# A change to a kernel

A Trainium2 kernel in raw Bass. Each change is traced through the code before it is run; then its result is given, and at the end why.

## The inputs

From the reference program:

~~~python
kernel_name = 'mk_xattn_ffn_d1_seqx_r2_6e580a'
~~~

The reference program's inputs, by name, type and shape:

~~~text
x: float32 [4, 2048, 512]
ctx_1024: float32 [4, 154, 512]
L0_xattn_Wq: float32 [512, 512]
L0_xattn_bq: float32 [512]
L0_xattn_Wk: float32 [512, 512]
L0_xattn_bk: float32 [512]
L0_xattn_Wv: float32 [512, 512]
L0_xattn_bv: float32 [512]
L0_xattn_Wo: float32 [512, 512]
L0_xattn_bo: float32 [512]
L0_ffn_w1: float32 [2048, 512]
L0_ffn_conv_w: float32 [2048, 1, 3]
L0_ffn_conv_b: float32 [2048]
L0_ffn_w2: float32 [512, 2048]
~~~

## The kernel

This version passes the check below. Parts that the changes do not touch are left out, as marked.

~~~python
from contextlib import ExitStack
import concourse.bass as bass
from concourse import mybir
ALU = mybir.AluOpType
ACT = mybir.ActivationFunctionType
AX = mybir.AxisListType
F32 = mybir.dt.float32
F16 = mybir.dt.float16
F8 = mybir.dt.float8e4
P = 128
HALF = 1536.0
ROUND = 1.5 * 2.0 ** 23
# ... lines 13 to 16 left out
def build(nc, x, ctx_in, Wq, bq, Wk, bk, Wv, bv, Wo, bo, w1, conv_w, conv_b, w2, out):
    NBATCH, L, D = x.shape
    S = ctx_in.shape[1]
    CH = w1.shape[0]
    HD = 32
    NG = D // P
    J = P // HD
    H = NG * J
    KT = D // P
    CT = CH // P
    TB = 512
    TT = TB // P
    BPB = L // TB
    NB = NBATCH * BPB
# ... lines 31 to 34 left out
    PAIR = 2 * S
    CG = CT // 4
    NS = NG * (J + 1)
    assert D == 512 and S0 < S <= SA and BPB == 4 and CG == 4 and TT == 4
    xf = x.rearrange("b l d -> (b l) d")
    of = out.rearrange("b l d -> (b l) d")
# ... lines 41 to 44 left out
    def at(t, per, k):
        return t * per + k
    with ExitStack() as ctx:
        def sb(name, shape, dt):
            return ctx.enter_context(nc.sbuf_tensor(name, shape, dt))
        def sem(name):
            return ctx.enter_context(nc.semaphore(name))
        identf = sb("identf", [P, P], F32)
# ... lines 53 to 57 left out
        negh = sb("negh", [P, P], F16)
# ... lines 59 to 66 left out
        csum2 = sb("csum2", [1, D], F16)
# ... lines 68 to 74 left out
        xr = sb("xr", [P, 4, TT, D], F32)
# ... lines 76 to 78 left out
        qs = sb("qs", [P, H, TB], F16)
# ... lines 80 to 82 left out
        srow = sb("srow", [P, TB], F32)
        h = sb("h", [P, CT // 2, TB, 2], F32)
        GW = TB + 2
        G0 = CT
        G1 = G0 + 4 * GW
        gall = sb("gall", [P, G1 + CT + 1], F32)
# ... lines 89 to 101 left out
        qm1 = sb("qm1", [P, 4, TT], F32)
# ... lines 103 to 108 left out
        negmT = sb("negmT", [H, TB], F16)
        ps = ctx.enter_context(nc.psum_tensor("ps", [P, 8, 512], F32))
        A = [ps[:, i, :] for i in range(6)]
        F = [ps[:, 6 + i, :] for i in range(2)]
# ... lines 113 to 119 stand in the diff
            return ps[:, 2 + 2 * (g % 2):4 + 2 * (g % 2), 0:2 * J * HV].rearrange("p u (e x) -> p u e x", x=HV)
        NF = NBATCH * (BPB - 1)
        N3 = 3 * NF
# ... lines 123 to 183 left out
        w_step = sem("w_step")
# ... lines 185 to 203 left out
        mx_ok = sem("mx_ok")
        mt_ok = sem("mt_ok")
        mtc = sem("mtc")
        m_in = sem("m_in")
# ... lines 208 to 216 left out
        x2_ok = sem("x2_ok")
# ... lines 218 to 222 left out
        xqc = sem("xqc")
        sr_ok = sem("sr_ok")
        src = sem("src")
        fx_out = [sem("fx_out_even"), sem("fx_out_odd")]
        fx_in = sem("fx_in")
        fx_dve = sem("fx_dve")
        fx_pw = sem("fx_pw")
        fx_act = sem("fx_act")
# ... lines 231 to 236 stand in the diff
        c2m_ok = sem("c2m_ok")
        c2p_ok = sem("c2p_ok")
        si_ok = sem("si_ok")
# ... lines 240 to 243 left out
        r2c = sem("r2c")
        u_ok = sem("u_ok")
        v_ok = sem("v_ok")
        hq_ok = sem("hq_ok")
        y_ok = sem("y_ok")
        out_ok = sem("out_ok")
        stored = sem("stored")
# ... lines 251 to 253 left out
        LASTU = 11
# ... lines 255 to 270 left out
        def score_tiles(c):
            n = LASTU + 1
            return range(NS * c // n, NS * (c + 1) // n) if c < n else range(0)
# ... lines 274 to 281 left out
        def s_is(s, n):
            return isinstance(s, int) and s == n
# ... lines 284 to 288 left out
        def _(sp):
# ... lines 290 to 318 left out
            for b in range(NBATCH):
                sp.dma_start(v_d[b * S + P:(b + 1) * S, :], vsb[b * HD:b * HD + S1, V_AT[0], :]).then_inc(v_out[0], 16)
# ... lines 321 to 326 left out
            def fetch_kb(b):
                for j in range(J):
                    sp.dma_start(kB[j * HD:(j + 1) * HD, :, j * S:(j + 1) * S],
                                 kh_d[j * HD:(j + 1) * HD, :, bass.ds(b * S, S)]).then_inc(kb_in, 16)
            def fetch_kv(b):
                for j in range(J):
                    for part, src_d in enumerate((kh_d, kh_d, kl_d)):
                        sp.dma_start(kst[part * HD:(part + 1) * HD, j:H:J, 0:S],
                                     src_d[j * HD:(j + 1) * HD, :, bass.ds(b * S, S)]).then_inc(kv_in, 16)
                sp.dma_start(va[:, :, 0:HD], v_d[bass.ds(b * S, P), :].rearrange("s (h d) -> s h d", h=H)).then_inc(kv_in, 16)
                for j in range(J):
                    sp.dma_start(vt[j * HD:j * HD + S1, :, j * HV:j * HV + HD],
                                 v_d[bass.ds(b * S + P, S1), :].rearrange("s (g j d) -> s g j d", g=NG, j=J)[:, :, j, :]
                                 ).then_inc(kv_in, 16)
            def slot(s, m, b_static, b=None):
                do_q, do_a, do_f, do_m = stages(s)
                nxt = None
                if m == BPB - 1 and do_q:
# ... lines 345 to 351 stand in the diff
                        load_x(s + 1, (m + 1) % 4)
                if nxt is not None:
                    if b is not None:
                        sp.wait_ge(sq_ok, at(s, 16, 16))
                    fetch_kb(nxt)
                    if b is not None:
                        sp.wait_ge(pv_ok, at(s, NS, NS))
# ... lines 359 to 363 left out
                if do_q:
                    sp.wait_ge(qh_ok, at(s, NG, 2 * NG))
                    sp.wait_ge(ql_ok, at(s, NG, 2 * NG))
                    if do_a:
                        sp.wait_ge(s_ok, at(s, NS, NS))
                    for j in range(J):
# ... lines 370 to 382 stand in the diff
                    sp.wait_ge(xqt_ok, KT * NB)
                    for bb in range(NBATCH):
                        sp.dma_start(fxr[9 * bb:9 * bb + 9, :], fx_d[12 * bb:12 * bb + 9, :]).then_inc(fx_in, 16)
# ... lines 386 to 392 stand in the diff
                                     fx2[3 * bb:3 * bb + 3, :]).then_inc(stored, 16)
                    for i in range(TT):
# ... lines 395 to 404 stand in the diff
            slot(2, 2, 0)
            with sp.Fori(0, NBATCH - 1) as b:
                for j in range(BPB):
# ... lines 408 to 414 stand in the diff
            gp.memset(identf[:], 0.0).then_inc(const_ok, 1)
            gp.memset(identh[:], 0.0).then_inc(const_ok, 1)
# ... lines 417 to 421 left out
            gp.memset(negh[:], -HALF).then_inc(const_ok, 1)
# ... lines 423 to 427 left out
            gp.memset(gall[:], 0.0).then_inc(const_ok, 1)
# ... lines 429 to 448 left out
            for j in range(J):
                gp.memset(vt[j * HD:j * HD + S1, :, j * HV + HD:(j + 1) * HV], 1.0).then_inc(const_ok, 1)
                one_by_one()
            gp.memset(kst[3 * HD:3 * HD + 1, :, 0:S], 1.0).then_inc(const_ok, 1)
            one_by_one()
            def slot(s, m, b_static, b=None):
                do_q, do_a, do_f, do_m = stages(s)
                for c in range(CT):
# ... lines 457 to 462 left out
                    if do_f and c in TAP.pool(s):
                        pool.wait_ge(c1_ok, at(s, CT, c + 1 - CT))
                        right = g[:, c % 4, 2:TB + 2]
                        gp.tensor_tensor(right, right, cw[:, c, 2:3].to_broadcast([P, TB]), ALU.mult).then_inc(c2m_ok, 1)
# ... lines 467 to 475 left out
                if do_f:
                    pool.wait_ge(r2c, at(s, 1, 0))
# ... lines 478 to 480 left out
        def _(pe):
            mm, tp = nc.tensor.matmul, nc.tensor.transpose
# ... lines 483 to 494 left out
            for k in range(KT):
                for half in range(2):
                    bank_free(n)
                    for bb in range(2):
                        b_ = 2 * half + bb
# ... lines 500 to 511 left out
            def w_sums(w):
                pe.wait_ge(w_step, 9 * w + 2)
                mm(F[w][:, 0:1], onesf[:], mw[:, w, 0:1], start=True, stop=True).then_inc(w_sum, 1)
            def w_turn(w, c):
                if c == 0:
                    pe.wait_ge(w_step, 9 * w + 8)
                if w or c >= 2:
                    pe.wait_ge(w_out, w * CT + c - 1)
                bank = halves(F[c % 2], 512)
                for k in range(KT):
                    src_ = w1tern[:, c, k * P:(k + 1) * P] if w == 0 else w2tern[:, k, c * P:(c + 1) * P]
                    r = tp(bank[:, k * P:(k + 1) * P], src_, identh[:])
                r.then_inc(w_tp, 1)
# ... lines 525 to 539 left out
            for k in range(NG):
                for half in range(2):
# ... lines 542 to 547 left out
                    split_products(A[2 + n % 2][:, 0:PAIR], terms).then_inc(su_kv, 1)
# ... lines 549 to 566 left out
            pe.wait_ge(su_kvh, 2 * NG + 1 + NBATCH)
            def slot(s, m, b_static, b=None):
                do_q, do_a, do_f, do_m = stages(s)
                ffn_before = not isinstance(s, int) or s >= 3
                batch = None
                if do_a and m == 0:
                    batch = b + 1 if b is not None else b_static
                def score(i):
                    gi, j = divmod(i, J + 1)
                    bank = A[i % 2]
                    if i < 2:
                        if i == 0:
# ... lines 579 to 586 stand in the diff
                        pe.wait_ge(e_ok, at(s, NS, i - 1))
                    first = m == 0
                    if j < J:
                        hh = gi * J + j
                        r = mm(bank, kst[:, hh, 0:P], qs[0:3 * HD + 1, hh, :], start=True, stop=True)
                        if first:
                            r = mm(bank[:, 0:S], identh[:], maskk[:], start=False, stop=True, skip_group_check=True)
                    else:
                        for q in range(J):
                            hh = gi * J + q
                            r = mm(bank[q * HD:(q + 1) * HD, :], kst[:, hh, P:SA], qs[0:3 * HD + 1, hh, :],
                                   start=True, stop=True, tile_position=(0, q * HD))
# ... lines 599 to 605 stand in the diff
                        pe.wait_ge(at_ok, at(s, NG, gi - 1))
                    pe.wait_ge(e_ok, at(s, NS, i + 1))
                    for t in range(TT):
                        o = obank(gi, t // 2)[:, (t % 2) * J * HV:(t % 2 + 1) * J * HV]
                        rhs = vt[:, gi, :]
# ... lines 611 to 635 stand in the diff
                        r = tp(halves(A[0], KT * N3)[:, k * N3:(k + 1) * N3], fxq[:, k * P:(k + 1) * P], identh[0:N3, 0:N3])
                    r.then_inc(fx_pe, 1)
                    mm(A[1][:, 0:N3], fq[:, 0:1].to_broadcast([N3, P]), identf[0:N3, 0:N3], start=True, stop=True).then_inc(fx_pe, 1)
                def fix_mm1():
                    pe.wait_ge(fx_act, 2)
                    for c in range(CT):
                        for k in range(KT):
                            r = mm(A[2 + c // 8][:, (c % 8) * N3:(c % 8 + 1) * N3], w1T[:, k, c * P:(c + 1) * P], fxT[:, k, :],
                                   start=k == 0, stop=k == KT - 1)
                    r.then_inc(fx_pe, 1)
                def fix_turn_pm():
                    pe.wait_ge(fx_dve, 19)
                    tp(A[0][0:NF, 0:P], fpm, identf[:]).then_inc(fx_pe, 1)
                def fix_scales():
                    pe.wait_ge(fx_dve, 24)
                    mm(A[1][:, 0:NF], fm2[:, 3:4].to_broadcast([NF, P]), identf[0:NF, 0:NF], start=True, stop=True).then_inc(fx_pe, 1)
# ... lines 652 to 657 left out
                def turn_x(ks):
                    for k in ks:
                        if k == 0:
                            pe.wait_ge(xn_ok, at(s, TT, 2 * TT))
                            if do_a:
                                pe.wait_ge(e_ok, at(s, NS, NS))
# ... lines 664 to 668 left out
                def project_q(k):
# ... lines 670 to 675 left out
                    split_products(A[k], terms).then_inc(q_ok, 1)
                def turn_o():
# ... lines 678 to 684 stand in the diff
                def project_out(i, k):
                    if i == 0 and k != 1:
                        pe.wait_ge(al_ok, at(s, NG, max(k + 1, 2)))
                    bank = OB[i]
                    for a, part in ((0, ah), (0, al), (1, ah)):
                        mm(bank, part(k)[:, i * P:(i + 1) * P], WoT[:, a, k, :], start=k == 0 and a == 0 and part is ah, stop=False)
                    if k == KT - 1:
                        mm(bank, onesh[0:2, 0:P], brow[:, 1, :], start=False, stop=True).then_inc(op_ok, 1)
                def query_scores(i, k):
                    mq = (m + 1) % BPB
                    n = i * NG + k
                    if n == 0:
                        if m == BPB - 1:
                            pe.wait_ge(kb_in, at(b + 1 if b is not None else b_static + 1, 64, 64))
                        pe.wait_ge(qh_ok, at(s, NG, 2 * NG))
                        pe.wait_ge(ql_ok, at(s, NG, 2 * NG))
                    if n >= 2:
                        pe.wait_ge(mx_ok, at(s, 16, 16 + n - 1))
                    masked = mq == 0 and i < 2
                    for half in range(2):
                        bank = A[2 * (n % 2) + half][:, 0:PAIR]
                        r = mm(bank, qhl[:, 0, k, i * P:(i + 1) * P], kB[:, k, half * PAIR:(half + 1) * PAIR],
                               start=True, stop=not masked)
                        if masked:
                            r = mm(bank, identh[:], maskq[:, i].unsqueeze(1).to_broadcast([P, 2, S]), start=False, stop=True)
                    r.then_inc(sq_ok, 1)
                def turn_maxima():
                    pe.wait_ge(mx_ok, at(s, 16, 32))
                    bank = halves(A[0], TB)
# ... lines 714 to 735 stand in the diff
                    if do_a:
                        pe.wait_ge(x2_ok, at(s, TT, 3))
                    for i in range(TT):
                        r = tp(F[0][:, i * P:(i + 1) * P], pm[:, i * P:(i + 1) * P], identf[:])
                    r.then_inc(pmt_ok, 1)
                def spread_scales():
                    pe.wait_ge(fm, at(s, 5, 0))
# ... lines 743 to 777 stand in the diff
                        pe.wait_ge(w_step, 9)
                        w_sums(1)
                    if s_is(s, NB) and c in (3, 5, 7, 9):
                        mm2((c - 3) // 2)
                    if s_is(s, NB) and c == 6:
                        fix_turn()
                    if s_is(s, NB) and c == 8:
                        fix_mm1()
                    if s_is(s, NB) and c == LASTU + 1:
# ... lines 787 to 797 stand in the diff
                    if do_a and k == 1:
                        turn_o()
                if s_is(s, -1):
                    for k in range(CT):
                        w_turn(0, k)
# ... lines 803 to 807 left out
                if do_f:
                    turn_pm()
                if do_a and do_m:
                    mm2(0)
                if do_f:
# ... lines 813 to 830 stand in the diff
                if s_is(s, 0):
                    w_colsums(1)
                if s_is(s, NB):
# ... lines 834 to 841 stand in the diff
            slot(2, 2, 0)
            with pe.Fori(0, NBATCH - 1) as b:
                for j in range(BPB):
                    slot(b * BPB + (BPB - 1 + j), (BPB - 1 + j) % BPB, None, b)
            for s in range(NB - 1, NB + 2):
                slot(s, s % BPB, s // BPB)
        @block.scalar
        def _(act):
            def copy(o, i, **kw):
                return nc.scalar.activation(o, i, ACT.Copy, **kw)
            n = 0
            for k in range(KT):
                for half in range(2):
                    act.wait_ge(su_tp, n + 1)
                    copy(ctxT[:, 0, k, half * PAIR:(half + 1) * PAIR], TURN[n % 4][:, 0:PAIR]).then_inc(su_hi, 1)
                    n += 1
            for WT in (WkT, WvT, WqT, WoT):
                for k in range(KT):
                    act.wait_ge(su_tp, n + 1)
                    copy(WT[:, 0, k, :], TURN[n % 4][:, :], scale=WS).then_inc(su_hi, 1)
                    n += 1
            n = 0
            for k in range(NG):
                for half in range(2):
# ... lines 866 to 869 left out
                    copy(khl[:, o:o + PAIR], A[2 + n % 2][:, 0:PAIR], scale=HD ** -0.5 / WS).then_inc(su_kvh, 1)
                    n += 1
            for b_ in range(-1, NBATCH):
# ... lines 873 to 877 left out
                for rows in (slice(bb * HD, bb * HD + S1) for bb in range(NBATCH)) if b_ < 0 else (slice(0, P),):
                    r = copy(vsb[rows, V_AT[b_ + 1], :], A[2 + n % 2][rows, :], scale=1.0 / WS)
# ... lines 880 to 882 left out
            def slot(s, m, b_static, b=None):
                do_q, do_a, do_f, do_m = stages(s)
                def exp(i):
                    act.wait_ge(s_ok, at(s, NS, i + 1))
# ... lines 887 to 894 stand in the diff
                    nc.scalar.activation(hc(c), g[:, c % 4, 0:TB], ACT.Identity, bias=cb[:, c:c + 1],
                                         scale=cw[:, c, 0:1]).then_inc(c0_ok, 1)
                def silu(c):
                    act.wait_ge(c2p_ok if c in TAP.pool(s) else c2_ok, TAP.done(s, c))
                    nc.scalar.activation(hc(c), hc(c), ACT.Silu).then_inc(si_ok, 1)
# ... lines 900 to 905 stand in the diff
                    act.wait_ge(u_ok if c in SCALE.pool(s) else v_ok, SCALE.done(s, c))
                    copy(hq(c), hc(c), bias=HALF).then_inc(hq_ok, 1)
                def rounded_late(c):
                    act.wait_ge(u_ok, SCALE.done(s - 1, c))
                    copy(hq(c), hc(c), bias=HALF).then_inc(hq_ok, 1)
                def normalise1(first):
                    if first == 0:
# ... lines 913 to 925 left out
                def x_high(k):
# ... lines 927 to 929 left out
                    copy(hl[:, 0, k, :], A[k]).then_inc(xth, 1)
                def q_high(k):
# ... lines 932 to 934 left out
                    copy(qhl[:, 0, k, :], A[k], scale=1.0 / WS).then_inc(qh_ok, 1)
                def at_high(k):
                    act.wait_ge(ot_ok, at(s, NG, k + 1))
                    copy(ah(k), OT[k]).then_inc(ah_ok, 1)
                for c in range(CT + 1):
# ... lines 940 to 942 left out
                    if s_is(s, NB) and c == 6:
                        act.wait_ge(fx_pe, 2)
                        copy(fxT.rearrange("p k t -> p (k t)"), halves(A[0], KT * N3)).then_inc(fx_act, 1)
                        copy(fsr, A[1][:, 0:N3]).then_inc(fx_act, 1)
                    if s_is(s, NB) and c == 11:
                        act.wait_ge(fx_dve, 18)
                        nc.scalar.activation(fh, fh, ACT.Silu).then_inc(fx_act, 1)
                    if do_a:
                        for i in score_tiles(c):
                            exp(i)
                    if do_m and not s_is(s, NB + 1):
# ... lines 954 to 959 stand in the diff
                    if do_q and c == LASTU + 1:
                        for k in range(KT):
                            x_high(k)
                    if do_f and do_a and c > LASTU:
                        for k in SILUS[c - LASTU - 1]:
                            silu(k)
                    if do_f and not do_a and c >= 4:
# ... lines 967 to 976 left out
                if s_is(s, NB):
                    act.wait_ge(fx_dve, 25)
                    copy(fhq, fh, bias=HALF).then_inc(fx_act, 1)
                if do_q:
                    for k in range(NG):
                        q_high(k)
                if do_f:
                    r2_copy()
                if do_a:
                    act.wait_ge(ln2, at(s, 14, 14))
# ... lines 987 to 992 stand in the diff
                if do_a:
                    for k in range(KT):
                        act.wait_ge(xqt_ok, at(s, KT, k + 2 - k % 2))
                        copy(xqT[:, k, :], xq_half(k)).then_inc(xqc, 1)
                if do_q:
                    act.wait_ge(mt_ok, at(s, 1, 2))
# ... lines 999 to 1007 stand in the diff
            ve = nc.vector
            dve.wait_ge(const_ok, CONSTS)
# ... lines 1010 to 1042 left out
            def w_mean(w):
                dve.wait_ge(w_nat, 64 * (w + 1))
                ve.tensor_reduce(wsum[:], stage.rearrange("p (c k) -> p c k", k=D), AX.X, ALU.add,
                                 apply_absolute_value=True).then_inc(w_step, 1)
                dve.wait_ge(w_step, 9 * w + 1)
                ve.tensor_reduce(mw[:, w, 0:1], wsum[:], AX.X, ALU.add).then_inc(w_step, 1)
            def w_quant(w):
# ... lines 1050 to 1053 left out
                ve.tensor_scalar(mw[:, w, 1:2], F[w][:, 0:1], 1.0 / (CH * D), EPS, ALU.mult, ALU.max).then_inc(w_step, 1)
                dve.wait_ge(w_step, k0 + 3)
                ve.reciprocal(mw[:, w, 2:3], mw[:, w, 1:2]).then_inc(w_step, 1)
                ve.tensor_scalar(mw[:, w, 3:4], mw[:, w, 1:2], 1.0 / QMAX, None, ALU.mult).then_inc(w_step, 1)
                dve.wait_ge(w_step, k0 + 5)
                ve.tensor_scalar(nat, nat, mw[:, w, 2:3], 1.0, ALU.mult, ALU.min).then_inc(w_step, 1)
                dve.wait_ge(w_step, k0 + 6)
                ve.tensor_scalar(nat, nat, -1.0, ROUND, ALU.max, ALU.add).then_inc(w_step, 1)
                dve.wait_ge(w_step, k0 + 7)
                ve.tensor_scalar(tern, nat, ROUND, None, ALU.subtract).then_inc(w_step, 1)
            def w_copy(w, c):
                dve.wait_ge(w_tp, w * CT + c + 1)
                src_ = halves(F[c % 2], 512)
                if w == 0:
                    o = w1T[:, :, c * P:(c + 1) * P]
                    src_ = src_.rearrange("p (k n) -> p k n", k=KT)
                else:
                    o = w2T[:, c, :]
                ve.tensor_copy(o, src_, saturate=False).then_inc(w_out, 1)
            def w_bias(w):
                dve.wait_ge(w_cs, w + 1)
                if w == 0:
                    ve.tensor_copy(bias1[:], F[0][:, 0:CT]).then_inc(w_step, 1)
                else:
                    ve.tensor_copy(csum2[:], F[0][0:1, :]).then_inc(w_step, 1)
# ... lines 1079 to 1087 left out
            def slot(s, m, b_static, b=None):
                do_q, do_a, do_f, do_m = stages(s)
# ... lines 1090 to 1103 left out
                def norm1():
                    dve.wait_ge(pw1, at(s, 1, 2))
                    rsqrt(ln1, s, 7, 10, nw1)
                    if do_a:
# ... lines 1108 to 1139 stand in the diff
                def fix_stats():
                    dve.wait_ge(fx_in, 16 * 2 * NBATCH)
                    ve.bn_stats(fst, fxr).then_inc(fx_dve, 1)
# ... lines 1143 to 1166 left out
                def fix_conv():
                    dve.wait_ge(fx_pe, 3)
                    dve.wait_ge(fx_act, 3)
                    for half in range(2):
                        o = slice(8 * half, 8 * half + 8)
                        ve.tensor_tensor(fg[:, o, :], A[2 + half][:, 0:8 * N3].rearrange("p (c t) -> p c t", c=8),
                                         bias1[:, o].unsqueeze(2).to_broadcast([P, 8, N3]), ALU.add).then_inc(fx_dve, 1)
                    dve.wait_ge(fx_dve, 14)
                    ve.tensor_tensor(fg, fg, fsr.unsqueeze(1).to_broadcast([P, CT, N3]), ALU.mult).then_inc(fx_dve, 1)
                    dve.wait_ge(fx_dve, 15)
                    fg4 = fg.rearrange("p c (t r) -> p c t r", r=3)
                    ve.tensor_tensor(fg4, fg4, cw[:].unsqueeze(2).to_broadcast([P, CT, NF, 3]), ALU.mult).then_inc(fx_dve, 1)
# ... lines 1179 to 1181 left out
                    ve.tensor_tensor(fh, fh, cb[:].unsqueeze(2).to_broadcast([P, CT, NF]), ALU.add).then_inc(fx_dve, 1)
# ... lines 1183 to 1185 left out
                def fix_scales():
                    dve.wait_ge(fx_pe, 4)
                    ve.tensor_reduce(fm2[:, 0:1], A[0][0:NF, 0:P], AX.X, ALU.max).then_inc(fx_dve, 1)
# ... lines 1189 to 1195 left out
                def fix_scaled():
                    dve.wait_ge(fx_pe, 5)
                    ve.tensor_tensor(fh, fh, A[1][:, 0:NF].unsqueeze(1).to_broadcast([P, CT, NF]), ALU.mult).then_inc(fx_dve, 1)
# ... lines 1199 to 1230 left out
                def x_low(k):
                    dve.wait_ge(xth, at(s, KT, KT + k + 1))
                    ve.tensor_tensor(hl[:, 1, k, :], A[k], hl[:, 0, k, :], ALU.subtract).then_inc(xtl, 1)
                def q_low(k):
                    dve.wait_ge(qh_ok, at(s, NG, NG + k + 1))
                    ve.scalar_tensor_tensor(out=qhl[:, 1, k, :], in0=A[k], scalar=1.0 / WS, in1=qhl[:, 0, k, :],
                                            op0=ALU.mult, op1=ALU.subtract).then_inc(ql_ok, 1)
                def attention(k):
                    dve.wait_ge(pv_ok, at(s, NS, (J + 1) * (k + 1)))
                    ve.reciprocal(rz[:, k], opair(k)[:, :, :, HD]).then_inc(rz_ok, 1)
# ... lines 1241 to 1246 left out
                    ve.tensor_tensor(osb[:, k, :].rearrange("p (u e d) -> p u e d", u=2, d=HD), opair(k)[:, :, :, 0:HD],
                                     rz[:, k].unsqueeze(3).to_broadcast([P, 2, 2 * J, HD]), ALU.mult).then_inc(at_ok, 1)
# ... lines 1249 to 1251 left out
                def residual(i):
# ... lines 1253 to 1255 left out
                    ve.scalar_tensor_tensor(out=xr[:, m, i, :], in0=OB[i], scalar=1.0 / WS, in1=xr[:, m, i, :],
                                            op0=ALU.mult, op1=ALU.add).then_inc(x2_ok, 1)
                    dve.wait_ge(x2_ok, at(s, TT, i + 1))
# ... lines 1259 to 1263 left out
                def maximum(i, k):
                    n = i * NG + k
                    dve.wait_ge(sq_ok, at(s, 16, 16 + n + 1))
                    if n == 0 and do_a:
                        dve.wait_ge(mt_ok, at(s, 1, 1))
                    banks = ps[:, 2 * (n % 2):2 * (n % 2) + 2, 0:PAIR].rearrange("p b (e s) -> p b e s", s=S)
                    ve.tensor_reduce(negm[:, i, k * J:(k + 1) * J].rearrange("p (b e) -> p b e", b=2), banks,
                                     AX.X, ALU.max, negate=True).then_inc(mx_ok, 1)
                def scaled(c):
                    dve.wait_ge(r2c, at(s, 1, 0))
# ... lines 1274 to 1286 left out
                def quantise():
                    dve.wait_ge(pw2, at(s, 1, 1))
                    rsqrt(ln2, s, 14, 5, nw2)
                    if not (isinstance(s, int) and s == 0):
                        dve.wait_ge(sr_ok, at(s, 1, 0))
                    ve.tensor_tensor(qm1[:, 0, :], qx[:, 2, :], nw2[:, 2, :], ALU.mult).then_inc(ln2, 1)
                    dve.wait_ge(ln2, at(s, 14, 9))
                    ve.tensor_scalar(qm1[:, 1, :], qm1[:, 0, :], EPS, None, ALU.max).then_inc(ln2, 1)
                    dve.wait_ge(ln2, at(s, 14, 10))
                    ve.reciprocal(qm1[:, 2, :], qm1[:, 1, :]).then_inc(ln2, 1)
                    ve.tensor_scalar(qm1[:, 0, :], qm1[:, 1, :], mw[:, 0, 3:4], None, ALU.mult).then_inc(dgs_ok, 1)
# ... lines 1298 to 1305 left out
                def result(i):
                    if i == 0 and not do_a:
                        dve.wait_ge(fx_out[m % 2], at(s, 16, -16 * (m % 2)))
                    dve.wait_ge(y_ok, at(s, TT, i + 1 - 2 * TT))
                    bank = YB[i] if do_a else A[4 + i % 2]
                    ve.scalar_tensor_tensor(out=xr[:, (m + 2) % 4, i, :], in0=bank, scalar=s2[:, m % 2, i:i + 1],
                                            in1=xr[:, (m + 2) % 4, i, :], op0=ALU.mult, op1=ALU.add).then_inc(out_ok, 1)
                for c in range(CT + 2):
# ... lines 1314 to 1328 left out
                    if s_is(s, NB) and c == 3:
                        fix_quantise()
                    if s_is(s, NB) and c == 9:
                        fix_conv()
                    if s_is(s, NB) and c == 12:
                        fix_absmax()
                    if s_is(s, NB) and c == 14:
                        fix_scales()
# ... lines 1337 to 1344 stand in the diff
                        norm1_part(c - 2)
                    if do_q and c == 6:
                        norm1_stats()
                    if do_q and c == 8:
                        norm1()
                    if do_q and c == 13:
# ... lines 1351 to 1354 left out
                if s_is(s, NB):
                    fix_scaled()
                if do_f:
                    absmax(0)
                if do_a:
                    for k in range(NG):
                        at_low(k)
# ... lines 1362 to 1370 stand in the diff
                    residual(2)
                if do_f:
                    scales2()
                if do_a:
                    residual(3)
                    norm2()
                if do_a and do_m:
# ... lines 1378 to 1396 stand in the diff
                    fix_result()
                if s_is(s, NB + 1):
                    for i in range(TT):
                        result(i)
# ... lines 1401 to 1425 left out
~~~

## The check

Each version is built for the chip and then run in the instruction-level simulator with its race detector on. The run must end, and the outputs must be finite and agree with the reference within bounds. A version can fail by a data race, a semaphore race, a deadlock, NaN or inf, wrong values, a read of memory that it has not written, or a refusal by the build. The simulator fills memory that was never written with NaN and refuses most reads of bytes that still belong to an earlier tile.

## Change 1, to the kernel above

~~~diff
--- before.py
+++ after.py
@@ -113,7 +113,7 @@
         TURN = [A[0], A[1], A[4], A[5]]
         OT = [A[5], A[4], F[0], F[1]]
         OB = [A[4], A[5], F[0], F[1]]
-        YB = [A[4], A[5], F[1], A[4]]
+        YB = [A[4], A[5], F[1], A[5]]
         def obank(g, half):
             return A[2 + 2 * (g % 2) + half]
         def opair(g):
@@ -231,6 +231,7 @@
         fx_pe = sem("fx_pe")
         h1_ok = sem("h1_ok")
         g_ok = sem("g_ok")
+        nb_ok = sem("nb_ok")
         c0_ok = sem("c0_ok")
         c1_ok = sem("c1_ok")
         c2_ok = sem("c2_ok")
@@ -345,7 +346,7 @@
                     nxt = b + 1 if b is not None else b_static + 1
                 if do_q:
                     if not isinstance(s, int) or s >= 3:
-                        sp.wait_ge(stored, at(s, 16, -32))
+                        sp.wait_ge(stored, at(s, 64, -128))
                     if s_is(s, 1):
                         sp.wait_ge(su_kv, 2 * NG + 1 + NBATCH)
                     if not s_is(s, -1):
@@ -370,13 +371,18 @@
                         for part, which in enumerate((0, 1, 0)):
                             sp.dma_start(qs[part * HD:(part + 1) * HD, j:H:J, :],
                                          qhl[j * HD:(j + 1) * HD, which, :, :]).then_inc(q_in, 16)
-                    sp.wait_ge(mtc, at(s, 1, 2))
-                    sp.dma_start(qs[3 * HD:3 * HD + 1, :, :], negmT[:]).then_inc(m_in, 16)
                 if do_a:
                     sp.wait_ge(x2_ok, at(s, TT, TT))
                     sp.dma_start(fx_d[bass.ds(3 * s, 2), :], xr[P - 2:P, m, TT - 1, :]).then_inc(fx_out[m % 2], 16)
                     sp.dma_start(fx_d[3 * NB:3 * NB + 1, :] if s_is(s, 0) else fx_d[bass.ds(3 * s - 1, 1), :],
                                  xr[0:1, m, 0, :]).then_inc(fx_out[m % 2], 16)
+                if do_m and not s_is(s, NB + 1):
+                    for i in range(TT):
+                        sp.wait_ge(out_ok, at(s, 4, i + 1 - 8))
+                        sp.dma_start(of[bass.ds((s - 2) * TB + i * P, P), :], xr[:, (m + 2) % 4, i, :]).then_inc(stored, 16)
+                if do_q:
+                    sp.wait_ge(mtc, at(s, 1, 2))
+                    sp.dma_start(qs[3 * HD:3 * HD + 1, :, :], negmT[:]).then_inc(m_in, 16)
                 if s_is(s, NB):
                     for q in fx_out:
                         sp.wait_ge(q, 16 * NB)
@@ -386,7 +392,7 @@
                         sp.dma_start(fx2[3 * bb:3 * bb + 3, :], fx_d[12 * bb:12 * bb + 9, :].rearrange("(m r) d -> m r d", r=3)[:, 1, :]
                                      ).then_inc(fx_in, 16)
                 if s_is(s, NB + 1):
-                    sp.wait_ge(stored, 16 * (NB - 1))
+                    sp.wait_ge(stored, 64 * (NB - 1))
                     sp.wait_ge(fx_dve, 26)
                     for bb in range(NBATCH):
                         sp.dma_start(of.rearrange("(n t) d -> n t d", t=TB)[4 * bb:4 * bb + 3, TB - 1, :],
@@ -395,10 +401,6 @@
                         sp.wait_ge(out_ok, at(s, 4, i + 1 - 8))
                         sp.dma_start(of[(s - 2) * TB + i * P:(s - 2) * TB + (i + 1) * P, :],
                                      xr[:, (m + 2) % 4, i, :]).then_inc(stored, 16)
-                elif do_m:
-                    sp.wait_ge(out_ok, at(s, 4, 4 - 8))
-                    sp.dma_start(of[bass.ds((s - 2) * TB, TB), :].rearrange("(i p) d -> p i d", p=P),
-                                 xr[:, (m + 2) % 4]).then_inc(stored, 16)
             slot(-1, BPB - 1, -1)
             slot(0, 0, 0)
             slot(1, 1, 0)
@@ -408,7 +410,7 @@
                     slot(b * BPB + (BPB - 1 + j), (BPB - 1 + j) % BPB, None, b)
             for s in range(NB - 1, NB + 2):
                 slot(s, s % BPB, s // BPB)
-            sp.wait_ge(stored, 16 * (NB - 1) + 16 * NBATCH + 16 * TT)
+            sp.wait_ge(stored, 64 * (NB - 1) + 16 * NBATCH + 16 * TT)
         @block.gpsimd
         def _(pool):
             gp = nc.gpsimd
@@ -579,8 +581,6 @@
                             pe.wait_ge(mx_ok, at(s, 16, 16))
                             pe.wait_ge(q_in, at(s, 192, 192))
                             pe.wait_ge(m_in, at(s, 16, 16))
-                            if not isinstance(s, int) or s >= 1:
-                                pe.wait_ge(src, at(s, 1, 0))
                             if batch is not None:
                                 pe.wait_ge(kv_in, at(batch, 272, 272))
                     else:
@@ -599,7 +599,7 @@
                         if first:
                             r = mm(bank[:, 0:S], identh[:], maskt[:], start=False, stop=True, skip_group_check=True)
                     r.then_inc(s_ok, 1)
-                def pv(i):
+                def pv(i, next_mm1=None):
                     gi, j = divmod(i, J + 1)
                     pr = pexp[:, i % 3, :]
                     if j == 0 and gi >= 2:
@@ -611,25 +611,31 @@
                         if j < J:
                             o = o[:, j * HV:(j + 1) * HV]
                             rhs = va[:, gi * J + j, :]
+                        if t == TT - 1 and next_mm1 is not None:
+                            h_bank_free(next_mm1)
                         r = mm(o, pr[:, t * P:(t + 1) * P], rhs, start=j == 0 and t % 2 == 0, stop=j == J, skip_group_check=True)
                     r.then_inc(pv_ok, 1)
                 def carry(bank):
                     mm(bank[:, 0:2], negh[:], onesh[:, 0:2], start=True, stop=True)
+                def h_bank_free(c):
+                    pe.wait_ge(g_ok, at(s, CT, c - 1 - CT))
                 def mm1(c):
-                    if c == 0:
-                        pe.wait_ge(src, at(s, 1, 0))
-                        if s_is(s, 1):
-                            pe.wait_ge(w_step, 18)
-                    if c >= 2:
-                        pe.wait_ge(g_ok, at(s, 2 * CT + 1, 2 * (c - 1) - 2 * CT - 1))
-                    elif c == 1 and not s_is(s, 1):
-                        pe.wait_ge(r2c, at(s, 1, -1))
-                    elif ffn_before:
-                        pe.wait_ge(out_ok, at(s, 4, 3 - 12))
-                    carry(F[(c + 1) % 2])
                     for k in range(KT):
                         r = mm(F[(c + 1) % 2], w1T[:, k, c * P:(c + 1) * P], xqT[:, k, :], start=k == 0, stop=k == KT - 1)
                     r.then_inc(h1_ok, 1)
+                def mm1_after_carry(c):
+                    h_bank_free(c)
+                    carry(F[(c + 1) % 2])
+                    mm1(c)
+                def mm1_ahead(c):
+                    if c == 0:
+                        pe.wait_ge(xqc, at(s, KT, KT))
+                        if do_m:
+                            pe.wait_ge(out_ok, at(s, 4, 3 - 8))
+                    if c == 1 or s_is(s, 0):
+                        pe.wait_ge(src, at(s, 1, 1))
+                    carry(F[(c + 1) % 2])
+                    mm1(c)
                 def fix_turn():
                     pe.wait_ge(fx_act, 1)
                     for k in range(KT):
@@ -678,7 +684,7 @@
                     pe.wait_ge(at_ok, at(s, NG, NG))
                     for k in range(NG):
                         if k == 2 and do_f:
-                            pe.wait_ge(g_ok, at(s, 2 * CT + 1, -1))
+                            pe.wait_ge(g_ok, at(s, CT, 0))
                         for t in range(TT):
                             r = tp(OT[k][:, t * P:(t + 1) * P], osb[:, k, t * P:(t + 1) * P], identf[:])
                         r.then_inc(ot_ok, 1)
@@ -714,22 +720,24 @@
                     for i in range(TT):
                         r = tp(bank[0:H, i * P:(i + 1) * P], negm[:, i, :], identh[:])
                     r.then_inc(mt_ok, 1)
-                def turn_xq():
-                    for k in range(KT):
+                def turn_xq(ks):
+                    for k in ks:
                         if k == 0:
                             pe.wait_ge(xq_ok, at(s, TT, TT))
-                            if do_m:
-                                pe.wait_ge(out_ok, at(s, 4, 4 - 8))
+                        if k == 2 and do_m:
+                            pe.wait_ge(out_ok, at(s, 4, 4 - 8))
                         bank = xq_half(k)
                         for i in range(TT):
                             r = tp(bank[:, i * P:(i + 1) * P], hlq(i)[:, k * P:(k + 1) * P], identh[:])
                         r.then_inc(xqt_ok, 1)
                 def spread_row():
-                    if do_q:
-                        pe.wait_ge(mx_ok, at(s, 16, 32))
                     pe.wait_ge(dgs_ok, at(s, 1, 1))
+                    if do_f:
+                        pe.wait_ge(r2c, at(s, 1, 0))
+                    if s_is(s, 0):
+                        pe.wait_ge(w_step, 18)
                     for i in range(TT):
-                        r = mm(A[1][:, i * P:(i + 1) * P], qm1[:, 0, i:i + 1].to_broadcast([P, P]), identf[:], start=True, stop=True)
+                        r = mm(F[0][:, i * P:(i + 1) * P], qm1[:, 0, i:i + 1].to_broadcast([P, P]), identf[:], start=True, stop=True)
                     r.then_inc(sr_ok, 1)
                 def turn_pm():
                     pe.wait_ge(pm_ok, at(s, 3, 0))
@@ -743,35 +751,39 @@
                     for i in range(TT):
                         r = mm(F[0][:, i * P:(i + 1) * P], qm2[:, 3, i:i + 1].to_broadcast([P, P]), identf[:], start=True, stop=True)
                     r.then_inc(r2_ok, 1)
-                def mm2(i):
-                    if i == 0:
-                        pe.wait_ge(hq_ok, at(s, CT, -CT))
-                    if do_a:
-                        bank = YB[i]
-                        if i < 3:
-                            pe.wait_ge(x2_ok, at(s, TT, (1, 2, 4)[i]))
-                        else:
-                            pe.wait_ge(out_ok, at(s, 4, 1 - 8))
-                    else:
-                        bank = A[4 + i % 2]
-                        if i >= 2:
+                def mm2(i, cs=range(CT)):
+                    bank = YB[i] if do_a else A[4 + i % 2]
+                    if cs[0] == 0:
+                        if i == 0:
+                            pe.wait_ge(hq_ok, at(s, CT, -CT))
+                        if do_a:
+                            if i < 3:
+                                pe.wait_ge(x2_ok, at(s, TT, (1, 2, 4)[i]))
+                            else:
+                                pe.wait_ge(out_ok, at(s, 4, 2 - 8))
+                        elif i >= 2:
                             pe.wait_ge(out_ok, at(s, 4, i - 1 - 8))
                         elif s_is(s, NB + 1):
                             pe.wait_ge(out_ok, at(s, 4, i + 3 - 12))
-                    mm(bank, negh[0:1, :], csum2[:], start=True, stop=False)
-                    for c in range(CT):
+                        mm(bank, negh[0:1, :], csum2[:], start=True, stop=False)
+                    for c in cs:
                         r = mm(bank, hq(c)[:, i * P:(i + 1) * P], w2T[:, c, :], start=False, stop=c == CT - 1)
-                    r.then_inc(y_ok, 1)
+                    if cs[-1] == CT - 1:
+                        r.then_inc(y_ok, 1)
                 for c in range(CT):
-                    if do_f and c != LASTU + 2:
-                        mm1(c)
-                        if c == LASTU + 1:
-                            mm1(c + 1)
+                    if do_f and not do_a and c >= 2:
+                        mm1_after_carry(c)
+                    if do_f and do_a and c >= 2:
+                        if c == LASTU + 2 or c == CT - 1:
+                            mm1_after_carry(c)
+                        else:
+                            mm1(c)
                     if do_a:
                         for i in score_tiles(c):
                             score(i)
                             if i >= 2:
-                                pv(i - 2)
+                                ends = do_f and i == score_tiles(c)[-1]
+                                pv(i - 2, c + 1 if ends else None)
                     if s_is(s, -1) and c == LASTU + 2:
                         w_sums(0)
                     if s_is(s, 0) and c == 8:
@@ -787,11 +799,11 @@
                         fix_turn_pm()
                     if s_is(s, NB) and c == CT - 1:
                         fix_scales()
-                    if do_q and c == LASTU + 1:
+                    if do_q and c == LASTU + 2:
                         turn_x(range(KT))
-                    if do_a and c == LASTU + 1:
-                        for i in range(NS - 2, NS):
-                            pv(i)
+                    if do_a and c == LASTU + 2:
+                        pv(NS - 2)
+                        pv(NS - 1, c + 1 if do_f else None)
                 for k in range(NG):
                     if do_q:
                         project_q(k)
@@ -813,18 +825,25 @@
                     spread_scales()
                 if do_a and do_m:
                     mm2(1)
+                    mm2(2, range(0, 8))
                 if s_is(s, 0):
                     pe.wait_ge(x2_ok, TT)
-                for i in range(TT):
-                    if do_a and i == 3:
-                        turn_xq()
-                    for k in range(NG):
-                        if do_q:
-                            query_scores(i, k)
-                        if s_is(s, 0):
-                            w_turn(1, i * NG + k)
-                    if do_a and do_m and i < 2:
-                        mm2(2 + i)
+                for n in range(TT * NG):
+                    if do_q:
+                        query_scores(n // NG, n % NG)
+                    if s_is(s, 0):
+                        w_turn(1, n)
+                    if do_a and do_m:
+                        if n < 2:
+                            mm2(2, range(8 + 4 * n, 12 + 4 * n))
+                        elif n < 6:
+                            mm2(3, range(4 * n - 8, 4 * n - 4))
+                    if do_a and not s_is(s, 0) and n == 6:
+                        spread_row()
+                    if do_a and n in (8, 9):
+                        turn_xq(range(2 * n - 16, 2 * n - 14))
+                    if do_a and not s_is(s, 0) and n in (13, 15):
+                        mm1_ahead((n - 13) // 2)
                 if s_is(s, NB + 1):
                     for i in range(TT):
                         mm2(i)
@@ -834,8 +853,10 @@
                     fix_mm2()
                 if do_q:
                     turn_maxima()
-                if do_a:
+                if s_is(s, 0):
                     spread_row()
+                    mm1_ahead(0)
+                    mm1_ahead(1)
             slot(-1, BPB - 1, -1)
             slot(0, 0, 0)
             slot(1, 1, 0)
@@ -887,8 +908,18 @@
                     if i >= 3:
                         act.wait_ge(pv_ok, at(s, NS, i - 2))
                     nc.scalar.activation(pexp[:, i % 3, :], A[i % 2], ACT.Exp).then_inc(e_ok, 1)
+                def neighbours(c):
+                    first = G0 + (c % 4) * GW
+                    last = first + TB
+                    act.wait_ge(g_ok, at(s, CT, c + 1 - CT))
+                    if m % 2 == 1:
+                        old = G1 + CT if m == 1 else G1 + c
+                        copy(gall[:, c:first + 1:first - c], gall[:, last:old + 1:old - last]).then_inc(nb_ok, 1)
+                    else:
+                        keep = G1 + c
+                        copy(gall[:, first:keep + 1:keep - first], gall[:, c:last + 1:last - c]).then_inc(nb_ok, 1)
                 def tap0(c):
-                    act.wait_ge(g_ok, at(s, 2 * CT + 1, 2 * (c + 1) - 2 * CT - 1))
+                    act.wait_ge(nb_ok, at(s, CT, c + 1 - CT))
                     if c == 0:
                         if s_is(s, 1):
                             act.wait_ge(w_tp, 2 * CT)
@@ -900,6 +931,9 @@
                 def r2_copy():
                     act.wait_ge(r2_ok, at(s, 1, 0))
                     copy(r2[:], F[0]).then_inc(r2c, 1)
+                def srow_copy():
+                    act.wait_ge(sr_ok, at(s, 1, 1))
+                    copy(srow[:], F[0]).then_inc(src, 1)
                 def rounded(c):
                     if c == 0 and do_m:
                         act.wait_ge(y_ok, at(s, TT, -TT))
@@ -954,6 +988,7 @@
                         for k in range(EARLY + 2 * c, min(EARLY + 2 * c + 2, CT)):
                             rounded_late(k)
                     if do_f and c >= 1:
+                        neighbours(c - 1)
                         tap0(c - 1)
                     if do_q and c in (10, 11):
                         normalise1(2 * (c - 10))
@@ -987,6 +1022,8 @@
                     for i in range(TT):
                         nc.scalar.activation(hlq(i), xr[:, m, i, :], ACT.Identity, bias=qb[:, 1, i:i + 1],
                                              scale=qm1[:, 3, i:i + 1]).then_inc(xq_ok, 1)
+                    if not s_is(s, 0):
+                        srow_copy()
                 if do_f:
                     for c in range(EARLY if do_a else CT):
                         rounded(c)
@@ -999,9 +1036,8 @@
                     if do_a:
                         act.wait_ge(m_in, at(s, 16, 16))
                     copy(negmT[:], halves(A[0], TB)[0:H, :]).then_inc(mtc, 1)
-                if do_a:
-                    act.wait_ge(sr_ok, at(s, 1, 1))
-                    copy(srow[:], A[1]).then_inc(src, 1)
+                if s_is(s, 0):
+                    srow_copy()
             slots(act, slot)
         @block.vector
         def _(dve):
@@ -1108,32 +1144,9 @@
                         dve.wait_ge(xn_ok, at(s, TT, TT))
                     ve.scalar_tensor_tensor(out=nb1[:], in0=mv1[:, :, 0], scalar=-1.0, in1=nw1[:, 2, :],
                                             op0=ALU.mult, op1=ALU.mult).then_inc(ln1, 1)
-                def neighbours(c):
-                    last = G0 + ((c - 1) % 4) * GW + TB
-                    first = G0 + (c % 4) * GW
-                    if c:
-                        dve.wait_ge(g_ok, at(s, 2 * CT + 1, 2 * c - 2 * CT - 1))
-                    elif not s_is(s, 1):
-                        dve.wait_ge(g_ok, at(s, 2 * CT + 1, -2 * CT - 1))
-                    if m % 2 == 1:
-                        old = G1 + CT if m == 1 else G1 + c
-                        a, b_, keep = last, old, c - 1
-                        o0, o1 = keep, first
-                    else:
-                        old = c
-                        a, b_, keep = old, last, G1 + c - 1
-                        o0, o1 = first, keep
-                    if c == 0:
-                        r = ve.tensor_copy(gall[:, first:first + 1], gall[:, old:old + 1])
-                    elif c == CT:
-                        r = ve.tensor_copy(gall[:, keep:keep + 1], gall[:, last:last + 1])
-                    else:
-                        r = ve.tensor_copy(gall[:, o0:o1 + 1:o1 - o0], gall[:, a:b_ + 1:b_ - a])
-                    r.then_inc(g_ok, 1)
                 def dequant(c):
                     if c >= 4:
                         dve.wait_ge(c2p_ok if c - 4 in TAP.pool(s) else c2_ok, TAP.done(s, c - 4))
-                    neighbours(c)
                     dve.wait_ge(h1_ok, at(s, CT, c + 1 - CT))
                     ve.scalar_tensor_tensor(out=g[:, c % 4, 1:TB + 1], in0=F[(c + 1) % 2], scalar=bias1[:, c:c + 1],
                                             in1=srow[:], op0=ALU.add, op1=ALU.mult).then_inc(g_ok, 1)
@@ -1337,8 +1350,6 @@
                     if do_f:
                         if c < CT:
                             dequant(c)
-                        if c == CT:
-                            neighbours(CT)
                         if c >= 2:
                             taps(c - 2)
                     if do_q and 2 <= c < 2 + TT:
@@ -1362,9 +1373,6 @@
                 if do_f:
                     absmax(1)
                     merge()
-                if do_q:
-                    for k in range(NG):
-                        q_low(k)
                 if do_a:
                     residual(0)
                     residual(1)
@@ -1378,19 +1386,21 @@
                     result(0)
                 if do_a:
                     quantise()
+                if do_q:
+                    for k in range(NG):
+                        q_low(k)
                 if do_a and do_m:
                     result(1)
                 if do_f:
                     for c in SCALE.dve(s):
                         scaled(c)
-                for i in range(TT):
-                    for k in range(NG):
-                        if do_q:
-                            maximum(i, k)
-                        if s_is(s, 0):
-                            w_copy(1, i * NG + k)
-                    if do_a and do_m and i < 2:
-                        result(i + 2)
+                for n in range(TT * NG):
+                    if do_a and do_m and n in (2, 6):
+                        result(2 + n // 6)
+                    if do_q:
+                        maximum(n // NG, n % NG)
+                    if s_is(s, 0):
+                        w_copy(1, n)
                 if s_is(s, 0):
                     w_bias(1)
                 if s_is(s, NB):
~~~

### Trace

1. Hunks in order.
- `YB[3]` moves from A[4] to A[5]. New semaphore `nb_ok`.
- SP: the block store becomes four stores (`stored` 64 a slot), placed before the `mtc` wait; the constants are rescaled.
- PE `score`: the `src` wait goes.
- PE `pv` takes `next_mm1`. `mm1` splits into `mm1`, `mm1_after_carry` and `mm1_ahead`. `g_ok` counts CT a slot.
- `turn_xq(ks)` is split. `spread_row` goes from A[1] to F[0]. `mm2` is cut into ranges of `cs`.
- `turn_x` and the last two `pv` move to c = 13. The query loop is rewoven.
- ACT: `neighbours` arrives from DVE; `srow_copy` reads F[0], earlier in the slot.
- DVE: `neighbours` goes, `q_low` follows `quantise`, and `result(2)`, `result(3)` sit at n = 2, 6.

2. Stores. At s=3 `stored` must reach `at(3,64,-128)` = 64, exactly the four stores of slot 2, with slot 3's not yet issued. No partial count of several DMAs is awaited, which matters because the Trainium skill's DMA page warns that in-flight DMAs sharing a semaphore can mix their +1s. Slots 2..NB give 64(NB-1), matching both end constants. Store i waits `at(s,4,i+1-8)`: i+1 at s=2. Both operands are [128, D]. The `mtc` wait now follows `out_ok` 4; DVE gives that at n=6, needing nothing from this slot's `m_in`. Closed.

3. `neighbours` indices. GW=514, G0=16, G1=2072. For c=0, m odd: the output `0:17:16` names 0 and 16; the input starts at last=528 and ends at old. For c=3 the input `2070:2076:5` names 2070 and 2075. For c=12 the output `12:17:4` names 12 and 16. Each slice has two elements and a positive step. With m=1, old = G1+CT = 2088, the last column of a tensor 2089 wide, zeroed by the memset. Odd m keeps in c and even m reads c; even m keeps in G1+c, which m=3 reads. The old values are the same.

4. Can `neighbours` race? `act.wait_ge(g_ok, at(s, CT, c + 1 - CT))` means c+1 at s=1, so dequant(c) is done. Pool's in-place multiply of columns 2:514 changes the last token, but it waits `c1_ok`, which follows tap0, which waits `nb_ok`. dequant(c) for c>=4 waits the completed taps of c-4, so it cannot overwrite a column ACT still reads. Column `first` was read by tap0(c-4), older through the same chain. The memset reaches ACT through DVE's `const_ok` wait and `g_ok`. Closed.

5. Bank waits of `mm1`. Tile c needs dequant(c-2), count c-1; `h_bank_free(c)` asks `at(s,CT,c-1-CT)`. NS=20 over 12 iterations gives tiles {0}, {1,2}, {3,4}, {5}, {6,7}, ..., {18,19}, none empty. At c=1 pv(0,2) waits for mm1(2); at c=11 pv(17,12) waits for mm1(12). c=12 has no pv, but mm1(13) goes through `mm1_after_carry`. pv(19,14) covers 14, and 15 carries its own wait. Slot NB uses its own wait for every c>=2. Every bank is covered.

6. Can a wait inside pv deadlock? At c the last matmul needs dequant(c-1), whose h1 was issued earlier and whose tap wait concerns c-5. Attention(0..2) need pv(4), pv(9), pv(14), issued with tiles 6, 11, 16, none the last of its iteration, so they are not among the newly delayed ones. Attention(3) needs pv(19), now behind dequant(12); DVE must place it after dequant(12). Those DVE lines are left out.

7. Does `turn_x` at c=13 jam? ACT's `x_high` at c=12 waits for it after tap0(11). PE's mm1(13) needs dequant(11), which needs the taps of 7. dequant(12) needs the taps of 8, already fed. At s=-1 `w_sums(0)` now precedes `turn_x`; it waits `w_step` 2 from `w_mean(0)`. The place of `w_mean(0)` on DVE is left out, so only a placement behind `x_low` would close a cycle.

8. `spread_row` in F[0]. Its previous reader is `r2_copy`; `pe.wait_ge(r2c, at(s, 1, 0))` closes that for s>=1. At s=0 `w_step` 18 follows `w_bias(1)`, the last F[0] reader. residual(2) precedes `quantise`, hence `dgs_ok`. mm1_ahead(1) overwrites F[0] only after `src`. Removing `src` from `score` is fitting, since A[1] no longer holds the row.

9. Is srow ready for the next slot's dequant(0)? For s>=1 mm1_ahead(0) waits `xqc`, not `src`. On ACT `srow_copy` comes before the `xqT` copies whose last increment gives `xqc`. The skill's PSUM page calls ScalarE's queue strict FIFO, and engine updates fire on completion. That alone is an issue-order statement; however, the old `mm1` printed only `src` before reading xqT, with `src` last after the `xqc` copies, so this design already uses a later ACT completion for earlier ones, unless an unseen `xqc` wait existed. Old srow readers are done: `turn_o` waits `g_ok` 16s before PE issues `spread_row`. This is the thinnest edge, with no contradicting line.

10. F[1] ahead. mm1_ahead(0) writes F[1], last read by result(2): `out_ok` 3 of the slot. At s=1 there is no mm2, and residual(3) precedes norm2, quantise, xq and `xqc`. At s=0 `src` follows `w_step` 18, after the w_copies. xqT's old mm1 readers precede `turn_xq` on PE, whose result feeds the ACT copy.

11. YB[3] and `turn_xq`. mm2(3) in A[5] waits `out_ok` 2, so result(1), A[5]'s reader, is done. `xq_half` is left out; ACT waiting in pairs (`k + 2 - k % 2`) fits two halves per bank. For k<2, `xq_ok` follows quantise, which follows result(0), and PE has already passed mm2(3)'s wait on result(1). For k>=2 `out_ok` 4 covers all results.

12. Woven query loop. mm2(2) covers 0..7, then 8..11 at n=0 and 12..15 at n=1. DVE's result(2) before maximum(2) needs queries 0, 1 and that tail, while query 2 needs only one maximum. mm2(3) runs 0..15 over n=2..5; result(3) sits before maximum(6), and query 5 needs four maxima. `spread_row` at n=6 needs quantise, already done. `turn_xq(2,3)` at n=9 needs result(3), already issued.

13. Is there a cycle through ACT? `srow_copy` needs n=6; `rounded` needs `y_ok` 4, finished at n=5, and scaling from Pool or DVE, with the DVE part before the maxima. `xqc` then needs n=9. PE waits for `xqc` at n=13, and none of those ACT waits needs n>=13.

14. `q_low` later. It reads A[0..3], which queries 0 and 1 overwrite only after `ql_ok`. Before it DVE needs, among other waits, `y_ok` 1, which PE supplies before the queries, and last slot's `sr_ok`. The accumulation of F[1] across queries shares no bank with A[0..3]. Closed.

15. Weighing. No printed line shows a fault. The riskiest new access is dequant(0)'s read of srow, closed by `pe.wait_ge(xqc, at(s, KT, KT))` with ACT's order. The left-out DVE placements of attention(3) and `w_mean(0)` leave some risk of deadlock. The forecast is a pass.

Verdict before the run: it passes the check (chance of passing: 73 in 100).

### Result

The version deadlocked.

~~~text
DeadlockException: Deadlock detected!
simulate(): machine quiescent with 76 timeline(s) still parked — deadlock:
  core 0 I-12853: parked on SemWait { wait: SyncWait { sync_type: semaphore, id: 164, ant_name: Some("fx_in"), wait_mode: sem_ge_imm, wait_value: Some(128), wait_reg: None }, receive_overhead_ns: 7 }
  core 0 I-1661: parked on SemWait { wait: SyncWait { sync_type: semaphore, id: 173, ant_name: Some("c1_ok"), wait_mode: sem_ge_imm, wait_value: Some(241), wait_reg: None }, receive_overhead_ns: 35 }
[cut]
~~~

## Trying a fix

The printed part of the message, which is cut, shows a wait for `fx_in` 128 and one for `c1_ok` 241. The first is DVE's `fix_stats`, `16 * 2 * NBATCH`, so NBATCH is 4 and NB is 16. The second is Pool's `at(s, CT, c + 1 - CT)` at s=16, c=0, downstream of DVE. In slot 16 the change puts the four stores, with `sp.wait_ge(out_ok, at(s, 4, i + 1 - 8))`, ahead of the block that issues the eight `fx_in` DMAs. SP then waits for `out_ok` 57, a result of slot 16, which DVE likely places after `fix_stats`. The old store followed that block. A repair can issue the `fx_in` DMAs before SP waits for slot 16's results. Moving the block up keeps the stores ahead of `mtc` in query slots.

~~~diff
--- before.py
+++ after.py
@@ -377,11 +377,4 @@
                     sp.dma_start(fx_d[3 * NB:3 * NB + 1, :] if s_is(s, 0) else fx_d[bass.ds(3 * s - 1, 1), :],
                                  xr[0:1, m, 0, :]).then_inc(fx_out[m % 2], 16)
-                if do_m and not s_is(s, NB + 1):
-                    for i in range(TT):
-                        sp.wait_ge(out_ok, at(s, 4, i + 1 - 8))
-                        sp.dma_start(of[bass.ds((s - 2) * TB + i * P, P), :], xr[:, (m + 2) % 4, i, :]).then_inc(stored, 16)
-                if do_q:
-                    sp.wait_ge(mtc, at(s, 1, 2))
-                    sp.dma_start(qs[3 * HD:3 * HD + 1, :, :], negmT[:]).then_inc(m_in, 16)
                 if s_is(s, NB):
                     for q in fx_out:
@@ -392,4 +385,11 @@
                         sp.dma_start(fx2[3 * bb:3 * bb + 3, :], fx_d[12 * bb:12 * bb + 9, :].rearrange("(m r) d -> m r d", r=3)[:, 1, :]
                                      ).then_inc(fx_in, 16)
+                if do_m and not s_is(s, NB + 1):
+                    for i in range(TT):
+                        sp.wait_ge(out_ok, at(s, 4, i + 1 - 8))
+                        sp.dma_start(of[bass.ds((s - 2) * TB + i * P, P), :], xr[:, (m + 2) % 4, i, :]).then_inc(stored, 16)
+                if do_q:
+                    sp.wait_ge(mtc, at(s, 1, 2))
+                    sp.dma_start(qs[3 * HD:3 * HD + 1, :, :], negmT[:]).then_inc(m_in, 16)
                 if s_is(s, NB + 1):
                     sp.wait_ge(stored, 64 * (NB - 1))
~~~

In slot 16 SP now needs only `fx_out` 256 on both semaphores and `xqt_ok` 64, all produced by slot 15, before it issues the eight DMAs. `fix_stats` gets its 128 and DVE can go on to the results that the stores await. No count or buffer changes, and this order held before the change. The remaining risk is a fault in slots 16 or 17 that the stop concealed, such as a bank or wait in the fix path. A pass is likely. Chance of passing: 84 in 100.

The patched version passed the check.

The pass confirms the repair of the cycle in slot NB, though the patched version was not run on a chip. The patch cures the fault: SP issues the `fx_in` DMAs first, as before the change. The four split stores, and their place ahead of `mtc` in query slots, stay. Only slot NB's stores lose their earlier place. The cause's order of DVE's results after `fix_stats` was a guess at left-out lines.

## Why change 1 failed

The rule comes from the code: each engine's waits run in program order, so a wait may not stand ahead of an issue that its own producer needs. Before the change, the store in `elif do_m:` stood behind the `fx_in` block.

The printed lines bear this out without the place of DVE's results. PE issues `mm2(3)` at c = 9, after mm1(9), whose `h_bank_free` needs dequant(7). The message shows DVE parked in `fix_stats` and Pool parked at its first tile, c = 0, which is therefore in `TAP.pool(s)`. dequant(4) waits for Pool's `c2p_ok` of that tile, so neither it nor dequant(7) could run, and the last of the four stores could not get its result. SP's own wait is not in the printed part of the message; it follows from the diff.

A chip would hang too (not run); the Trainium skill's page on debugging hangs lists unsatisfiable semaphore waits as a cause.

The trace in hindsight. Step 2 went wrong. It checked the moved stores only against the wait behind them in ordinary slots: "The `mtc` wait now follows `out_ok` 4; DVE gives that at n=6, needing nothing from this slot's `m_in`." It did not run slot NB, although its own count of "Slots 2..NB" includes it. There the block behind the stores is the `fx_in` loads, and the results do not come from the query loop.

The diff shows the move: the removed `elif do_m:` stood after that block, and the new lines stand before it. The lines `if s_is(s, NB) and c in (3, 5, 7, 9):` on PE and `if s_is(s, NB) and c == 3:` on DVE were there to check it against.

Step 15's "No printed line shows a fault." is therefore false. It looked for a deadlock in attention(3) and `w_mean(0)`, neither of which needed a change in the patched version. Step 13 searched for a cycle through ACT only. The recounted figures of step 5 (tile ranges) and step 2 (64 a slot) hold.

To carry over. When a blocking wait moves ahead of other instructions on one engine, list everything now behind it, DMA issues included, in ordinary slots and in each special slot, and ask whether the awaited producer needs any of it.
